# A change to a kernel

A Trainium2 kernel in raw Bass. Each change is traced through the code before it is run; then its result is given, and at the end why.

## The inputs

From the reference program:

~~~python
kernel_name = 'mk_xattn_seq_d4_seqx_r8_01e98c'
~~~

The reference program's inputs, by name, type and shape:

~~~text
x: float32 [16, 128, 256]
ctx_1024: float32 [16, 128, 128]
pos_1xS: int32 [1, 128]
mask_BxS_ik0: int32 [16, 128]
mask_BxS2_bk0: bool [16, 128]
L0_xattn_W_mem: float32 [256, 128]
L0_xattn_W_gate: float32 [256, 512]
L0_xattn_b_gate: float32 [256]
L0_xattn_norm_w: float32 [256]
L1_xattn_ln_in_w: float32 [256]
L1_xattn_ln_post_attn_w: float32 [256]
L1_xattn_ln_post_cross_w: float32 [256]
L1_xattn_v_qkv: float32 [256, 768]
L1_xattn_l_qkv: float32 [256, 768]
L1_xattn_v_dense: float32 [256, 256]
L1_xattn_l_dense: float32 [256, 256]
L1_xattn_cq_w: float32 [256, 128]
L1_xattn_ckv_w: float32 [128, 256]
L1_xattn_cdense_w: float32 [128, 256]
L1_xattn_v_gate: float32 [256, 688]
L1_xattn_v_up: float32 [256, 688]
L1_xattn_v_down: float32 [688, 256]
L1_xattn_l_gate: float32 [256, 688]
L1_xattn_l_up: float32 [256, 688]
L1_xattn_l_down: float32 [688, 256]
L2_xattn_ln_q_g: float32 [256]
L2_xattn_ln_q_b: float32 [256]
L2_xattn_Wq: float32 [256, 1024]
L2_xattn_Wkv: float32 [128, 2048]
L2_xattn_Wo: float32 [1024, 256]
L2_xattn_attn_gate: float32 [1]
L2_xattn_ln_ff_g: float32 [256]
L2_xattn_ln_ff_b: float32 [256]
L2_xattn_W1: float32 [256, 1024]
L2_xattn_W2: float32 [1024, 256]
L2_xattn_ff_gate: float32 [1]
L3_xattn_ln_q_g: float32 [256]
L3_xattn_ln_q_b: float32 [256]
L3_xattn_Wq: float32 [256, 1024]
L3_xattn_Wkv: float32 [128, 2048]
L3_xattn_Wo: float32 [1024, 256]
L3_xattn_attn_gate: float32 [1]
L3_xattn_ln_ff_g: float32 [256]
L3_xattn_ln_ff_b: float32 [256]
L3_xattn_W1: float32 [256, 1024]
L3_xattn_W2: float32 [1024, 256]
L3_xattn_ff_gate: float32 [1]
~~~

## The kernel

This version passes the check below. Parts that the changes do not touch are left out, as marked.

~~~python
from contextlib import ExitStack
import numpy as np
import concourse.bass as bass
from concourse import mybir
F32 = mybir.dt.float32
BF16 = mybir.dt.bfloat16
I32 = mybir.dt.int32
U8 = mybir.dt.uint8
ALU = mybir.AluOpType
ACT = mybir.ActivationFunctionType
AX_X = mybir.AxisListType.X
P = 128
B = 16
D = 256
DC = D // P
ROWS = 2
UNITS = 2
ITERS = B // (ROWS * UNITS)
TOK = ROWS * P
BANKS = 8
BANK = 512
HEADS = 16
QUAD = 4
GROUPS = HEADS // QUAD
HD1 = D // HEADS
HDC = P // HEADS
HD2 = 64
INNER = HEADS * HD2
IC = INNER // P
EXPERTS = 2
FF1 = 688
F1C = -(-FF1 // P)
FF2 = 1024
F2C = FF2 // P
ROPE_BASE = 10000.0
# ... lines 36 to 42 stand in the diff
    table, at = {}, 0
    for name, chunks, width in parts:
# ... lines 45 to 50 left out
W1B, W1B_COLS = layout([("gate0", DC, F1C * P), ("up0", DC, F1C * P), ("gate1", DC, F1C * P),
                        ("up1", DC, F1C * P), ("down0", F1C, D), ("down1", F1C, D)])
W2A, W2A_COLS = layout([("q", DC, INNER), ("kv", 1, 2 * INNER), ("o", IC, D)])
W2B, W2B_COLS = layout([("w1", DC, FF2), ("w2", F2C, D)])
WA_COLS = max(W1A_COLS, W2A_COLS)
# ... lines 56 to 110 stand in the diff
    "out0": "tanh gated fused stats aggr square mean eps rstd",
    "norm_self": "stats aggr square mean eps pow rstd xn", "norm_mlp": "stats aggr square mean eps pow rstd xn",
# ... lines 113 to 164 stand in the diff
            return ctx.enter_context(nc.sbuf_tensor(name, shape, dt))
        sems = {}
        for kind, events in EVENTS.items():
            for e in events:
                sems[kind, e] = ctx.enter_context(nc.semaphore(f"{kind}_{e}"))
        def sem(name):
            return ctx.enter_context(nc.semaphore(name))
        consts_in = sem("consts_in")
        weights_att = sem("weights_att")
        weights_ff = sem("weights_ff")
        x_in = [sem(f"x_in{u}") for u in range(UNITS)]
# ... lines 176 to 181 left out
        zeroed = sem("zeroed")
        primed = sem("primed")
# ... lines 184 to 186 left out
        w_att = sb("w_att", [P, WA_COLS])
        w_ff = sb("w_ff", [P, WF_COLS])
# ... lines 189 to 191 left out
        hT = [sb(f"hT{u}", [P, EXPERTS * F1C * TOK]) for u in range(UNITS)]
        kbd = [sb(f"kbd{u}", [P, IC * ROWS * 2 * P]) for u in range(UNITS)]
# ... lines 194 to 201 stand in the diff
        stats = sb("stats", [P, UNITS, ROWS, 6])
        aggr = sb("aggr", [P, UNITS, ROWS, 2])
# ... lines 204 to 212 left out
        head_rows = sb("head_rows", [P, 8 + HEADS])
# ... lines 214 to 221 left out
        media = p_ring[2][0:1, :].bitcast(U8)
# ... lines 223 to 228 left out
        ps = [ctx.enter_context(nc.psum_tensor(f"bank{k}", [P, BANK], F32)) for k in range(BANKS)]
# ... lines 230 to 240 left out
        def v_view(kind, u):
            w = head_width(kind) + 1
            at = ROWS * HEADS * (HD1 + 1) if kind == "cross" else 0
            return v[u][:, at:at + ROWS * HEADS * w].rearrange("p (b h w) -> p b h w", b=ROWS, h=HEADS)
        class View:
            pass
        views = []
        for u in range(UNITS):
# ... lines 249 to 253 left out
            w.coT = h[:, 1792:2048]
            w.qT2 = h[:, 0:IC * TOK].rearrange("p (m t) -> p m t", m=IC)
# ... lines 256 to 261 stand in the diff
            w.mix = o[u][:, 512:1024].rearrange("p (b d) -> p b d", b=ROWS)
            w.z = o[u][:, 1024:1536].rearrange("p (b d) -> p b d", b=ROWS)
            w.fused = o[u][:, 1536:2048].rearrange("p (b d) -> p b d", b=ROWS)
# ... lines 265 to 271 stand in the diff
            at = {"self": b * D, "cross": 512 + b * P, "media": b * INNER}[kind] + (1024 if kind != "media" else 0)
            return o[u][:, at + g * QUAD * w:at + (g + 1) * QUAD * w].rearrange("p (h w) -> p h w", w=w)
        def rows(it, u):
            return bass.ds(it * (UNITS * ROWS) + u * ROWS, ROWS)
# ... lines 276 to 293 stand in the diff
        FF_LOADS = {0: 1, 2: 2, 4: 3, 6: 4}
        CTX_BEFORE = {0: 0, 1: ITERS, 3: 2 * ITERS, 5: 3 * ITERS}
        block = ctx.enter_context(nc.Block())
        @block.sync
        def _(sp):
            for dst, src in ((rope_tab, "rope_tab"), (token, "token"), (pos_i, "pos"), (tt, "tt"), (media, "media"),
                             (gates, "gates"), (ident, "ident"), (causal, "causal"), (head_rows, "head_rows"),
                             (vec, "vec"), (rows0, "rows0")):
                sp.dma_start(dst[:, :] if len(dst.shape) == 2 else dst[:, :, :], dram[src]).then_inc(consts_in, 16)
            sp.dma_start(w_ff[:, 0:W0_COLS], dram["w0"]).then_inc(weights_ff, 16)
            sp.dma_start(w_att[:, 0:W1A_COLS], dram["w1a"]).then_inc(weights_att, 16)
            for (kind, event), n in PRIME.items():
                if n:
                    sp.sem_inc(sems[kind, event], n)
            sp.sem_inc(primed, 1)
            def load_ctx(ph, it, u, reader):
# ... lines 310 to 340 stand in the diff
        @block.tensor
        def _(pe):
            def mm(dst, lhsT, rhs, first, last):
                return pe.matmul(dst, lhsT, rhs, start=first, stop=last)
            def done(ins, s):
                ins.then_inc(sems[s[0], "mm"], 1)
            def turn(s, dst_of, blocks):
                bank = ps[dst_of]
                for i, src in enumerate(blocks):
                    t = pe.transpose(bank[:, i * P:(i + 1) * P], src, ident[:])
                done(t, s)
# ... lines 352 to 418 left out
            def qkT(ph, it, s, bank):
                u, at = s[1], 0 if s[0] == "qT" else D
# ... lines 421 to 427 stand in the diff
                    wait(pe, ph, it, ("qT", u), "copied")
                    wait(pe, ph, it, ("kT", u), "copied")
                    mm(bank[:, :], ident16[:, :], causal16[:, :].unsqueeze(1).broadcast_to([P, QUAD, P]), True, False)
                    t = mm(bank[:, :], w.qT1[:, b, g // 2, :], w.k1[:, b, heads, :], False, True)
                elif kind == "cross":
                    wait(pe, ph, it, ("cq", u), "copied")
                    wait(pe, ph, it, ("ck", u), "copied")
                    t = mm(bank[:, :], w.cqT[:, b * P:(b + 1) * P], w.k1[:, b, heads, :], True, True)
                else:
                    wait(pe, ph, it, ("q2", u, g), "copied")
                    wait(pe, ph, it, ("k2", u, g), "copied")
                    settle(pe, "tensor")
                    mm(bank[:, :], ones16[0:1, :], media16[0:1, row(it, u, b), :].broadcast_to([1, QUAD, P]), True, False)
                    for m in (2 * g, 2 * g + 1):
                        half = (m % 2) * 2 * P
                        t = mm(bank[:, half:half + 2 * P], w.qT2[:, m, b * P:(b + 1) * P], w.k2[:, m, b, :, :],
# ... lines 444 to 460 stand in the diff
                u, b = s[1:]
                wait(pe, ph, it, s, "masked")
                turn(s, ph.bank[s], [xn[u][:, b, e, c * P:(c + 1) * P] for e in range(EXPERTS) for c in range(DC)])
            def dense(ph, it, s, bank):
                u = s[1]
                for b in range(ROWS):
                    wait(pe, ph, it, ("maskedT", u, b), "copied")
# ... lines 468 to 482 left out
            def ctx_here(ph, it, u):
                pe.wait_ge(ctx_in[u], it * 16 + 16 * (CTX_BEFORE[ph.index] + 1))
            def ck(ph, it, s, bank):
                u = s[1]
                ctx_here(ph, it, u)
                done(mm(bank[:, 0:TOK], weight(w_att, W1A, "ckv")[:, 0, 0:P], ctxT[u][:, :], True, True), s)
            def cv(ph, it, s, bank):
                u = s[1]
                for b in range(ROWS):
                    t = mm(bank[:, b * P:(b + 1) * P], ctxT[u][:, b * P:(b + 1) * P],
                           weight(w_att, W1A, "ckv")[:, 0, P:2 * P], True, True)
# ... lines 494 to 501 stand in the diff
                wait(pe, ph, it, ("coT", u), "copied")
                for b in range(ROWS):
# ... lines 504 to 506 left out
            def hidden1(ph, it, s, bank):
                u, e, j = s[1:]
                wait(pe, ph, it, ("xvT" if e == 0 else "xlT", u), "copied")
# ... lines 510 to 543 left out
            def v2(ph, it, s, bank):
                u, b, j = s[1:]
                at = INNER + j * BANK
                done(mm(bank[:, :], ctxT[u][:, b * P:(b + 1) * P], weight(w_att, W2A, "kv")[:, 0, at:at + BANK],
# ... lines 548 to 555 stand in the diff
                wait(pe, ph, it, ("oT2", u, ROWS - 1, 1), "copied")
# ... lines 557 to 561 left out
            def w1(ph, it, s, bank):
                u, j = s[1:]
                wait(pe, ph, it, ("nT", u), "copied")
# ... lines 565 to 578 left out
            stages = dict(memT=memT, mem=mem, score0=score0, turn0=turn0, mix0=mix0, mixT=mixT, gate0=gate0,
                          xvT=expertT, xlT=expertT, qk=qk, v1=v1, qT=qkT, kT=qkT, scores=scores, turn=turn_p,
                          values=values, maskedT=maskedT, dense=dense, nT=nT, cq=cq, ck=ck, cv=cv, coT=coT,
                          cdense=cdense, gate1=hidden1, up1=hidden1, down=down, q2=q2, k2=k2, v2=v2, oT2=oT2,
                          wo=wo, w1=w1, w2=w2)
            pe.wait_ge(consts_in, 16 * 11)
# ... lines 585 to 606 stand in the diff
                ins.then_inc(sems[s[0], event], 1)
            def copy(ph, it, s, dst, src):
                wait(dve, ph, it, s, "mm")
                done(dve.tensor_copy(dst, src), s, "copied")
            def mem(ph, it, s, bank):
# ... lines 612 to 640 left out
            def out0(ph, it, s, bank):
# ... lines 642 to 647 left out
                dve.wait_ge(x_in[u], it * 16 + 16)
                done(dve.scalar_tensor_tensor(out=w.fused, in0=w.z, scalar=0.5, in1=w.x0, op0=ALU.mult, op1=ALU.add),
                     s, "fused")
                wait(dve, ph, it, s, "fused")
                spread(ph, it, s, lambda b: w.fused[:, b, :])
            def norm(ph, it, s, bank):
                u = s[1]
# ... lines 655 to 661 stand in the diff
                    x_b = x_all[:, row(it, u, b), :]
                    if s[0] in ("norm_self", "norm_mlp"):
                        for e in range(EXPERTS):
# ... lines 665 to 671 left out
            def qk(ph, it, s, bank):
# ... lines 673 to 681 left out
                dve.tensor_tensor(by_sin[:, :, 0:half], heads[:, :, half:HD1],
# ... lines 683 to 715 stand in the diff
                done(dve.reciprocal(rinv[:, i % 2, :], r[:, :, w - 1]), s, "rinv")
                wait(dve, ph, it, s, "rinv")
# ... lines 718 to 720 left out
            def dense(ph, it, s, bank):
# ... lines 722 to 724 left out
                done(dve.tensor_tensor(x_u, bank[:, :].rearrange("p (b d) -> p b d", b=ROWS), x_u, ALU.add), s, "added")
# ... lines 726 to 739 left out
            def end(ph, it, s, bank):
                u = s[1]
                x_u = x_all[:, rows(it, u), :]
                if ph.index == 0:
                    wait(dve, ph, it, ("out0", u), "rstd")
                    for b in range(ROWS):
                        t = dve.scalar_tensor_tensor(out=x_all[:, row(it, u, b), :], in0=views[u].fused[:, b:b + 1, :],
# ... lines 747 to 753 stand in the diff
                    t = dve.tensor_tensor(x_u, r, x_u, ALU.add)
                else:
                    n = {("wo", 2): 0, ("w2", 2): 1, ("wo", 3): 2, ("w2", 3): 3}[job[0], ph.layer]
                    t = dve.scalar_tensor_tensor(out=x_u, in0=r, scalar=tgates[:, n:n + 1], in1=x_u,
# ... lines 758 to 764 stand in the diff
            dve.wait_ge(setup_v, 1)
            dve.tensor_scalar(pos_f[:, 1, :], pos_f[:, 0, :], 0.0, float(P), ALU.is_lt, ALU.mult).then_inc(setup_v, 1)
# ... lines 767 to 778 left out
            dve.tensor_scalar(media16[:, :, :], media[:, :].rearrange("p (b t) -> p b t", b=B), 0.0, MASKED,
                              ALU.is_equal, ALU.mult).then_inc(setup_v, 1)
# ... lines 781 to 786 left out
            dve.wait_ge(setup_pe, 1)
# ... lines 788 to 801 stand in the diff
                ins.then_inc(sems[s[0], event], 1)
            def copy(ph, it, s, dst, src, scale=1.0, event="copied", func=ACT.Copy):
                wait(act, ph, it, s, "mm")
                done(act.activation(dst, src, func, scale=scale), s, event)
            def memT(ph, it, s, bank):
# ... lines 807 to 830 left out
            def v1(ph, it, s, bank):
                copy(ph, it, s, v_view("self", s[1])[:, :, :, 0:HD1],
                     bank[:, :].rearrange("p (b h d) -> p b h d", b=ROWS, h=HEADS))
# ... lines 834 to 848 stand in the diff
                     bank[:, :].rearrange("p (e c t) -> p e c t", e=EXPERTS, c=DC))
            def nT(ph, it, s, bank):
# ... lines 851 to 886 left out
            def w1(ph, it, s, bank):
                u, j = s[1:]
# ... lines 889 to 906 stand in the diff
                ins.then_inc(sems[s[0], event], 1)
            def to_rstd(ph, it, s, bank):
# ... lines 909 to 929 left out
            def qk(ph, it, s, bank):
                u, b = s[1:]
                wait(pool, ph, it, s, "halves")
# ... lines 933 to 960 stand in the diff
    if rows_to > k:
# ... lines 962 to 994 left out
    kinds = a["mask_BxS_ik0"].T
# ... lines 996 to 1009 left out
    given, dram = {}, {}
# ... lines 1011 to 1013 left out
        dram[name] = nc.dram_tensor(f"in_{name}", array.shape, mybir.dt.from_np(array.dtype), kind="ExternalInput").ap()
# ... lines 1015 to 1018 left out
~~~

## The check

Each version is built for the chip and then run in the instruction-level simulator with its race detector on. The run must end, and the outputs must be finite and agree with the reference within bounds. A version can fail by a data race, a semaphore race, a deadlock, NaN or inf, wrong values, a read of memory that it has not written, or a refusal by the build. The simulator fills memory that was never written with NaN and refuses most reads of bytes that still belong to an earlier tile. The race detector takes semaphore waits and drains, with what follows from them, as order. Queue order serves between TensorE's matmuls and transposes, except in the row-tile case below; on another engine it does not order a compute instruction's write after an earlier compute instruction's read, whatever the distance. It also counts as data races, when nothing orders them, two engines on one PSUM bank and 32-partition quadrant, reads included; two matmuls from different row tiles of one tiling mode into one bank and quadrant; and two Pool instructions in which different Q7 cores both read or both write the same 16 partitions, the cores being counted from each operand's start partition. A wait on an engine's compute instruction covers its earlier compute instructions. Most reads of SBUF or PSUM bytes last written under another tensor's name are refused, padding included.

## Change 1, to the kernel above

~~~diff
--- before.py
+++ after.py
@@ -36,7 +36,8 @@
 EPS_RMS = 1e-6
 EPS_LN = 1e-5
 MASKED = -(2.0 ** 100)
-P_RING = 3
+P_RING = 4
+PT_RING = 2
 SKEW_T = 2
 SKEW_O = 3
 def layout(parts):
@@ -56,55 +57,87 @@
 WF_COLS = max(W0_COLS, W1B_COLS, W2B_COLS)
 VEC = {n: DC * i for i, n in enumerate(
     ["self_w", "cross_w", "mlp_w", "q_g2", "q_b2", "ff_g2", "ff_b2", "q_g3", "q_b3", "ff_g3", "ff_b3"])}
-def both(*kinds):
-    return [(k, u) for k in kinds for u in range(UNITS)]
-def attention_order(kind):
-    groups = [(u, b, g) for u in range(UNITS) for b in range(ROWS) for g in range(GROUPS)]
-    steps = []
+A_, B_ = range(UNITS)
+def here(*steps):
+    return [(s, 0) for s in steps]
+def ahead(*steps):
+    return [(s, 1) for s in steps]
+def attention(streams):
+    groups = [(kind, u, b, g) for kind, u in streams for b in range(ROWS) for g in range(GROUPS)]
+    slots = []
     for i in range(len(groups) + SKEW_O):
+        slot = []
         if i < len(groups):
-            steps.append(("scores", kind, i) + groups[i])
+            slot += here(("scores",) + groups[i])
         if 0 <= i - SKEW_T < len(groups):
-            steps.append(("turn", kind, i - SKEW_T) + groups[i - SKEW_T])
+            slot += here(("turn",) + groups[i - SKEW_T])
         if 0 <= i - SKEW_O < len(groups):
-            steps.append(("values", kind, i - SKEW_O) + groups[i - SKEW_O])
-    return steps
+            slot += here(("values",) + groups[i - SKEW_O])
+        slots.append(slot)
+    return slots
+def weave(slots, *sides):
+    filled = [list(slot) for slot in slots]
+    for steps, first, last in sides:
+        n = last - first + 1
+        for i, s in enumerate(steps):
+            filled[first + i * n // len(steps)].append(s)
+    return [s for slot in filled for s in slot]
 def steps_memory():
-    return both("load", "memT", "mem", "score0", "turn0", "mix0", "mixT", "gate0", "out0", "end")
+    def first(u):
+        return [(k, u) for k in ("memT", "mem", "score0", "turn0", "mix0")]
+    def second(u):
+        return [(k, u) for k in ("mixT", "gate0", "out0", "end")]
+    return (weave([here(s) for s in second(A_)], (here(*first(B_)), 0, 3))
+            + weave([here(s) for s in second(B_)], (ahead(*first(A_)), 0, 3)))
 def steps_self():
-    s = both("load", "norm_self", "xvT", "xlT")
-    for u in range(UNITS):
-        s += [("qk", u, 0), ("qk", u, 1), ("v1", u)]
-    s += both("qT", "kT")
-    s += attention_order("self")
-    for u in range(UNITS):
-        s += [("maskedT", u, 0), ("maskedT", u, 1)]
-    s += both("dense")
-    s += both("norm_cross", "nT", "cq", "ck", "cv")
-    s += attention_order("cross")
-    s += both("coT", "cdense", "end")
-    return s
+    def pre(u):
+        return [("xvT", u), ("xlT", u), ("qk", u, 0), ("qk", u, 1), ("v1", u), ("kT", u), ("qT", u)]
+    def mid(u):
+        return [("maskedT", u, 0), ("maskedT", u, 1), ("dense", u), ("norm_cross", u), ("ck", u), ("cv", u),
+                ("nT", u), ("cq", u)]
+    def tail(u):
+        return [("coT", u), ("cdense", u), ("end", u)]
+    n = ROWS * GROUPS
+    return weave(attention([("self", A_), ("self", B_), ("cross", A_), ("cross", B_)]),
+                 (here(*pre(B_)), 0, n - 2),
+                 (here(*mid(A_)), n + SKEW_O, 2 * n - 2),
+                 (here(*mid(B_)), 2 * n + SKEW_O, 3 * n - 2),
+                 (here(*tail(A_)), 3 * n + SKEW_O, 3 * n + SKEW_O + 2),
+                 (ahead(("norm_self", A_), ("norm_self", B_)), 3 * n, 3 * n + 1),
+                 (ahead(*pre(A_)), 3 * n + SKEW_O + 2, 4 * n + SKEW_O - 1),
+                 (here(*tail(B_)), 4 * n + SKEW_O - 1, 4 * n + SKEW_O - 1))
 def steps_mlp1():
-    s = both("norm_mlp", "xvT", "xlT")
-    for u in range(UNITS):
-        for e in range(EXPERTS):
-            for j in range(F1C // 2):
-                s += [("gate1", u, e, j), ("up1", u, e, j)]
-    return s + both("down", "end")
+    def hidden(u):
+        return [(k, u, e, j) for e in range(EXPERTS) for j in range(F1C // 2) for k in ("gate1", "up1")]
+    h = len(hidden(A_))
+    return weave([here(s) for s in hidden(A_) + hidden(B_) + [("down", A_), ("down", B_)]],
+                 (here(("xvT", B_), ("xlT", B_)), 0, h - 4),
+                 (ahead(("norm_mlp", A_), ("norm_mlp", B_)), h, h + 2),
+                 (here(("end", A_)), 2 * h + 1, 2 * h + 1),
+                 (ahead(("xvT", A_), ("xlT", A_)), 2 * h, 2 * h),
+                 (here(("end", B_)), 2 * h + 1, 2 * h + 1))
 def steps_attn2():
-    s = both("load", "norm_q", "nT")
-    for u in range(UNITS):
-        s += [("q2", u, j) for j in range(IC // 2)] + [("k2", u, j) for j in range(IC // 2)]
-        s += [("v2", u, b, j) for b in range(ROWS) for j in range(2)]
-    s += attention_order("media")
-    for u in range(UNITS):
-        s += [("oT2", u, b, j) for b in range(ROWS) for j in range(2)]
-    return s + both("wo", "end")
+    def pre(u):
+        return ([("nT", u)] + [("k2", u, j) for j in range(IC // 2)]
+                + [("v2", u, b, j) for b in range(ROWS) for j in range(2)] + [("q2", u, j) for j in range(IC // 2)])
+    def tail(u):
+        return [("oT2", u, b, j) for b in range(ROWS) for j in range(2)] + [("wo", u), ("end", u)]
+    n = ROWS * GROUPS
+    return weave(attention([("media", A_), ("media", B_)]),
+                 (here(*pre(B_)), 0, n - 2),
+                 (here(*tail(A_)), n + SKEW_O, n + SKEW_O + 2),
+                 (ahead(("norm_q", A_), ("norm_q", B_)), n, n + 1),
+                 (ahead(*pre(A_)), n + SKEW_O + 2, 2 * n + SKEW_O - 1),
+                 (here(*tail(B_)), 2 * n + SKEW_O - 1, 2 * n + SKEW_O - 1))
 def steps_ff2():
-    s = both("norm_ff", "nT")
-    for u in range(UNITS):
-        s += [("w1", u, j) for j in range(F2C // 2)]
-    return s + both("w2", "end")
+    def hidden(u):
+        return [("w1", u, j) for j in range(F2C // 2)]
+    h = F2C // 2
+    return weave([here(s) for s in hidden(A_) + hidden(B_) + [("w2", A_), ("w2", B_)]],
+                 (here(("nT", B_)), 0, 0),
+                 (ahead(("norm_ff", A_), ("norm_ff", B_)), 1, h - 1),
+                 (ahead(("nT", A_)), 2 * h - 1, 2 * h - 1),
+                 (here(("end", A_), ("end", B_)), 2 * h + 1, 2 * h + 1))
 EVENTS = {
     "memT": "mm copied", "mem": "mm copied", "score0": "mm max exp", "turn0": "mm copied",
     "mix0": "mm rinv normed", "mixT": "mm copied", "gate0": "mm biased",
@@ -113,52 +146,62 @@
     "norm_cross": "stats aggr square mean eps rstd xn", "norm_q": "stats aggr eps rstd xn",
     "norm_ff": "stats aggr eps rstd xn",
     "xvT": "mm copied", "xlT": "mm copied", "qk": "mm halves sum", "v1": "mm copied", "qT": "mm copied",
-    "kT": "mm copied", "scores": "mm max exp", "turn": "mm copied", "values": "mm rinv normed",
-    "maskedT": "masked mm copied", "dense": "mm added", "nT": "mm copied", "cq": "mm copied", "ck": "mm copied",
+    "kT": "mm flat copied", "scores": "mm max exp", "turn": "mm copied", "values": "mm rinv normed",
+    "maskedT": "masked mm copied", "dense": "mm added", "nT": "mm copied", "cq": "mm copied", "ck": "mm flat copied",
     "cv": "mm copied", "coT": "mm copied", "cdense": "mm", "gate1": "mm silu", "up1": "mm h",
     "down": "mm", "q2": "mm copied", "k2": "mm copied", "v2": "mm copied", "oT2": "mm copied",
     "wo": "mm", "w1": "mm gelu", "w2": "mm", "end": "done",
 }
 EVENTS = {kind: events.split() for kind, events in EVENTS.items()}
-EMPTIED = {k: e[-1] for k, e in EVENTS.items()} | {"qk": "halves"}
+EMPTIED = {k: e[-1] for k, e in EVENTS.items()} | {"qk": "halves", "kT": "flat", "ck": "flat"}
 LAST = {"cdense", "down", "wo", "w2"}
 class Phase:
-    def __init__(self, index, layer, steps, before):
-        self.index, self.layer, self.steps = index, layer, steps
+    def __init__(self, index, layer, body, before):
+        self.index, self.layer, self.body = index, layer, body
+        self.prologue = [s for s, early in body if early]
+        self.own = [s for s, early in body if not early]
         self.of_kind, self.place = {}, {}
-        for s in steps:
+        for s in self.prologue + self.own:
             n = self.of_kind.get(s[0], 0)
             self.place[s] = n
             self.of_kind[s[0]] = n + 1
         self.base = dict(before)
         self.after = {k: before.get(k, 0) + ITERS * self.of_kind.get(k, 0) for k in {*before, *self.of_kind}}
-        jobs = [s for s in steps if "mm" in EVENTS.get(s[0], ())]
+        jobs = [s for s, _ in body if "mm" in EVENTS[s[0]]]
         self.bank = {s: i % BANKS for i, s in enumerate(jobs)}
-        last = {self.bank[s]: s for s in jobs}
-        self.held_by = {}
-        now = {}
-        for s in jobs:
-            k = self.bank[s]
-            self.held_by[s] = (now[k], 0) if k in now else (last[k], 1)
-            now[k] = s
-    def count(self, step, event, it, back=0):
+    def count(self, step, event, it):
         kind = step[0]
-        per = self.of_kind[kind]
         before = PRIME.get((kind, event), 0) + self.base.get(kind, 0)
-        return it * per + (before + self.place[step] + 1 - back * per)
+        return it * self.of_kind[kind] + (before + self.place[step] + 1)
     def earlier(self, step, n):
-        same = [s for s in self.steps if s[0] == step[0]]
+        same = sorted((s for s in self.place if s[0] == step[0]), key=self.place.get)
         at = self.place[step] - n
         return same[at % len(same)], -(at // len(same))
 PHASES = []
-for _layer, _steps in [(0, steps_memory()), (1, steps_self()), (1, steps_mlp1()), (2, steps_attn2()),
-                       (2, steps_ff2()), (3, steps_attn2()), (3, steps_ff2())]:
-    PHASES.append(Phase(len(PHASES), _layer, _steps, PHASES[-1].after if PHASES else {}))
+for _layer, _body in [(0, steps_memory()), (1, steps_self()), (1, steps_mlp1()), (2, steps_attn2()),
+                      (2, steps_ff2()), (3, steps_attn2()), (3, steps_ff2())]:
+    PHASES.append(Phase(len(PHASES), _layer, _body, PHASES[-1].after if PHASES else {}))
+def between(ph):
+    new = [(ph, 0, s) for s in ph.prologue] if ph else []
+    if ph is None or ph.index:
+        old = PHASES[ph.index - 1 if ph else -1]
+        done, out, places = 0, [], len(old.prologue)
+        for s, early in old.body:
+            if not early:
+                out.append((old, ITERS - 1, s))
+                continue
+            places -= 1
+            until = len(new) if not places else -(-len(new) * (len(old.prologue) - places) // len(old.prologue))
+            out += new[done:until]
+            done = until
+        return out
+    return new
 PRIME = {(k, EMPTIED[k]): max(ph.of_kind.get(k, 0) for ph in PHASES) for k in EVENTS}
 for _k in LAST:
     del PRIME[_k, "mm"]
-for _k in ("cv", "v2", "mem", "values"):
-    PRIME[_k, "mm"] = max(ph.of_kind.get(_k, 0) for ph in PHASES)
+for _k, _e in (("cv", "mm"), ("v2", "mm"), ("mem", "mm"), ("gate0", "mm"), ("out0", "fused"), ("kT", "copied"),
+               ("ck", "copied"), ("qk", "sum")):
+    PRIME[_k, _e] = max(ph.of_kind.get(_k, 0) for ph in PHASES)
 def build(nc, dram, out):
     with ExitStack() as ctx:
         def sb(name, shape, dt=F32):
@@ -194,8 +237,8 @@
         v = [sb(f"v{u}", [P, ROWS * HEADS * (HD2 + 1)]) for u in range(UNITS)]
         o = [sb(f"o{u}", [P, ROWS * INNER]) for u in range(UNITS)]
         p_ring = [sb(f"p{i}", [P, BANK]) for i in range(P_RING)]
-        pT_ring = [sb(f"pT{i}", [P, BANK]) for i in range(P_RING)]
-        nmax = sb("nmax", [P, P_RING + 1, QUAD])
+        pT_ring = [sb(f"pT{i}", [P, BANK]) for i in range(PT_RING)]
+        nmax = sb("nmax", [P, P_RING, QUAD])
         rinv = sb("rinv", [P, 2, QUAD])
         rsum0 = sb("rsum0", [P, UNITS, ROWS])
         rinv0 = sb("rinv0", [P, UNITS, ROWS])
@@ -256,6 +299,8 @@
             w.oT2 = w.qT2
             w.h1 = h[:, :].rearrange("p (e f t) -> p e f t", e=EXPERTS, f=F1C)
             w.h2 = h[:, 0:F2C * TOK].rearrange("p (f t) -> p f t", f=F2C)
+            w.k_flat = h[:, 512:1024]
+            w.ck_flat = h[:, 2048:2304]
             w.k1 = kbd[u][:, :].rearrange("p (b h t) -> p b h t", b=ROWS, h=HEADS)
             w.k2 = kbd[u][:, :].rearrange("p (m b s t) -> p m b s t", m=IC, b=ROWS, s=2)
             w.x0 = o[u][:, 0:512].rearrange("p (b d) -> p b d", b=ROWS)
@@ -265,7 +310,7 @@
             w.xT0 = h[:, 0:512].rearrange("p (c t) -> p c t", c=DC)
             w.memT = h[:, 512:1024].rearrange("p (c t) -> p c t", c=DC)
             w.mixT = h[:, 1024:1536].rearrange("p (b c t) -> p b c t", b=ROWS, c=DC)
-            w.mem = v[u][:, 0:512].rearrange("p (b d) -> p b d", b=ROWS)
+            w.mem = kbd[u][:, 0:512].rearrange("p (b d) -> p b d", b=ROWS)
             views.append(w)
         def out_of(kind, u, b, g):
             w = head_width(kind)
@@ -276,18 +321,25 @@
         def row(it, u, b):
             return bass.ds(it * (UNITS * ROWS) + (u * ROWS + b), 1)
         def wait(eng, ph, it, step, event, back=0):
-            eng.wait_ge(sems[step[0], event], ph.count(step, event, it, back))
+            eng.wait_ge(sems[step[0], event], ph.count(step, event, it - back))
         def settle(eng, name):
             eng.sem_inc(settled[name], 1)
-        def phase_start(eng, ph):
-            if ph.index:
-                eng.wait_ge(sems["end", "done"], PRIME["end", "done"] + ph.base["end"])
-            else:
-                eng.wait_ge(primed, 1)
-        def unit_free(eng, ph, it, u):
-            wait(eng, ph, it, ("end", u), "done", back=1)
-        def final(ph, s):
-            return [t for t in ph.steps if t[0] in (LAST | {"out0"}) and t[1] == s[1]][-1]
+        def final(ph, u):
+            return [s for s in ph.own if s[0] in LAST and s[1] == u][0]
+        def run(eng, stages, ready=None):
+            for ph in PHASES:
+                if ready:
+                    ready(ph)
+                for p, it, s in between(ph):
+                    if s[0] in stages:
+                        stages[s[0]](p, it, s, ps[p.bank[s]] if s in p.bank else None)
+                with eng.Fori(0, ITERS - 1) as it:
+                    for s, early in ph.body:
+                        if s[0] in stages:
+                            stages[s[0]](ph, it + early, s, ps[ph.bank[s]] if s in ph.bank else None)
+            for p, it, s in between(None):
+                if s[0] in stages:
+                    stages[s[0]](p, it, s, ps[p.bank[s]] if s in p.bank else None)
         VECTOR_SETUP = 17
         SCALAR_SETUP = 1
         ATT_LOADS = {1: 1, 3: 2, 5: 3}
@@ -310,31 +362,47 @@
                 wait(sp, ph, it, reader, "mm", back=1)
                 sp.dma_start(ctxT[u][:, :].rearrange("p (b t) -> p b t", b=ROWS),
                              dram["ctxT"][:, rows(it, u), :]).then_inc(ctx_in[u], 16)
+            def ended(ph):
+                wait(sp, ph, ITERS - 1, ("end", B_), "done")
             for ph in PHASES:
-                phase_start(sp, ph)
-                if ph.index == 1:
-                    sp.dma_start(w_ff[:, 0:W1B_COLS], dram["w1b"]).then_inc(weights_ff, 16)
-                if ph.index in (2, 4):
-                    sp.dma_start(w_att[:, 0:W2A_COLS], dram["w2a" if ph.index == 2 else "w3a"])\
-                      .then_inc(weights_att, 16)
-                if ph.index in (3, 5):
-                    sp.dma_start(w_ff[:, 0:W2B_COLS], dram["w2b" if ph.index == 3 else "w3b"])\
-                      .then_inc(weights_ff, 16)
-                if ph.index in (2, 4):
-                    continue
-                with sp.Fori(0, ITERS) as it:
-                    for u in range(UNITS):
-                        if ph.index == 0:
-                            unit_free(sp, ph, it, u)
-                            sp.dma_start(views[u].x0, dram["x"][:, rows(it, u), :]).then_inc(x_in[u], 16)
+                if ph.index == 0:
+                    with sp.Fori(0, ITERS) as it:
+                        for u in range(UNITS):
+                            wait(sp, ph, it, ("gate0", u), "mm", back=1)
                             sp.dma_start(views[u].xT0, dram["xT"][:, :, bass.ds(it * (UNITS * TOK) + u * TOK, TOK)])\
                               .then_inc(xT_in[u], 16)
                             load_ctx(ph, it, u, ("mem", u))
-                        elif ph.index == 1:
+                            wait(sp, ph, it, ("out0", u), "fused", back=1)
+                            sp.dma_start(views[u].x0, dram["x"][:, rows(it, u), :]).then_inc(x_in[u], 16)
+                if ph.index == 1:
+                    for u in range(UNITS):
+                        wait(sp, PHASES[0], ITERS - 1, ("mem", u), "mm")
+                        load_ctx(ph, 0, u, ("cv", u))
+                    ended(PHASES[0])
+                    sp.dma_start(w_ff[:, 0:W1B_COLS], dram["w1b"]).then_inc(weights_ff, 16)
+                    with sp.Fori(1, ITERS) as it:
+                        for u in range(UNITS):
                             load_ctx(ph, it, u, ("cv", u))
-                        elif ph.index in (3, 5):
-                            load_ctx(ph, it, u, ("v2", u, ROWS - 1, 1))
-                        else:
+                    ended(ph)
+                    sp.dma_start(w_att[:, 0:W2A_COLS], dram["w2a"]).then_inc(weights_att, 16)
+                if ph.index in (3, 5):
+                    reader = lambda u: ("v2", u, ROWS - 1, 1)
+                    for u in range(UNITS):
+                        before, last = (PHASES[1], ("cv", u)) if ph.index == 3 else (PHASES[3], reader(u))
+                        wait(sp, before, ITERS - 1, last, "mm")
+                        load_ctx(ph, 0, u, reader(u))
+                    ended(PHASES[ph.index - 1])
+                    sp.dma_start(w_ff[:, 0:W2B_COLS], dram["w2b" if ph.index == 3 else "w3b"])\
+                      .then_inc(weights_ff, 16)
+                    with sp.Fori(1, ITERS) as it:
+                        for u in range(UNITS):
+                            load_ctx(ph, it, u, reader(u))
+                    if ph.index == 3:
+                        ended(ph)
+                        sp.dma_start(w_att[:, 0:W2A_COLS], dram["w3a"]).then_inc(weights_att, 16)
+                if ph.index == 6:
+                    with sp.Fori(0, ITERS) as it:
+                        for u in range(UNITS):
                             wait(sp, ph, it, ("end", u), "done")
                             sp.dma_start(out[:, rows(it, u), :], x_all[:, rows(it, u), :]).then_inc(out_done, 16)
             sp.wait_ge(out_done, 16 * ITERS * UNITS)
@@ -421,7 +489,7 @@
                 wait(pe, ph, it, ("qk", u, ROWS - 1), "sum")
                 turn(s, ph.bank[s], [qk_of(u, b)[:, at + c * P:at + (c + 1) * P] for b in range(ROWS) for c in range(DC)])
             def scores(ph, it, s, bank):
-                kind, i, u, b, g = s[1:]
+                kind, u, b, g = s[1:]
                 w = views[u]
                 heads = slice(g * QUAD, (g + 1) * QUAD)
                 if kind == "self":
@@ -444,17 +512,16 @@
                                False, m % 2 == 1)
                 done(t, s)
             def turn_p(ph, it, s, bank):
-                i = s[2]
                 wait(pe, ph, it, ("scores",) + s[1:], "exp")
-                turn(s, ph.bank[s], [p_ring[i % P_RING][:, j * P:(j + 1) * P] for j in range(QUAD)])
+                turn(s, ph.bank[s], [p_ring[ph.place[s] % P_RING][:, j * P:(j + 1) * P] for j in range(QUAD)])
             def values(ph, it, s, bank):
-                kind, i, u, b, g = s[1:]
+                kind, u, b, g = s[1:]
                 wait(pe, ph, it, ("turn",) + s[1:], "copied")
                 if (b, g) == (0, 0):
                     wait(pe, ph, it, {"self": ("v1", u), "cross": ("cv", u), "media": ("v2", u, ROWS - 1, 1)}[kind], "copied")
                 w = head_width(kind) + 1
                 for j in range(QUAD):
-                    t = mm(bank[:, j * w:(j + 1) * w], pT_ring[i % P_RING][:, j * P:(j + 1) * P],
+                    t = mm(bank[:, j * w:(j + 1) * w], pT_ring[ph.place[s] % PT_RING][:, j * P:(j + 1) * P],
                            v_view(kind, u)[:, b, g * QUAD + j, :], True, True)
                 done(t, s)
             def maskedT(ph, it, s, bank):
@@ -494,8 +561,7 @@
                 done(t, s)
             def coT(ph, it, s, bank):
                 u = s[1]
-                wait(pe, ph, it, ("values", "cross", UNITS * ROWS * GROUPS - 1 - (UNITS - 1 - u) * ROWS * GROUPS,
-                                  u, ROWS - 1, GROUPS - 1), "normed")
+                wait(pe, ph, it, ("values", "cross", u, ROWS - 1, GROUPS - 1), "normed")
                 turn(s, ph.bank[s], [o[u][:, 1536 + b * P:1536 + (b + 1) * P] for b in range(ROWS)])
             def cdense(ph, it, s, bank):
                 u = s[1]
@@ -548,8 +614,7 @@
                         True, True), s)
             def oT2(ph, it, s, bank):
                 u, b, j = s[1:]
-                i = (u * ROWS + b) * GROUPS + GROUPS - 1
-                wait(pe, ph, it, ("values", "media", i, u, b, GROUPS - 1), "normed")
+                wait(pe, ph, it, ("values", "media", u, b, GROUPS - 1), "normed")
                 turn(s, ph.bank[s], [o[u][:, b * INNER + m * P:b * INNER + (m + 1) * P] for m in range(4 * j, 4 * j + 4)])
             def wo(ph, it, s, bank):
                 u = s[1]
@@ -585,22 +650,47 @@
             pe.wait_ge(setup_v, 5)
             pe.matmul(ps[0][:, 0:2 * HD1], pos_hot, rope_tab[:], start=True, stop=True).then_inc(setup_pe, 1)
             pe.wait_ge(setup_v, VECTOR_SETUP)
+            pe.wait_ge(primed, 1)
+            holder = {}
+            def job(ph, it, s):
+                k = ph.bank[s]
+                if k in holder:
+                    p, when, held = holder[k]
+                    if held[0] in LAST:
+                        held = ("end", held[1])
+                    wait(pe, p, when, held, EMPTIED[held[0]])
+                    if s[0] == "scores" and held[0] in ("q2", "k2"):
+                        settle(pe, "tensor")
+                stages[s[0]](ph, it, s, ps[k])
+                holder[k] = (ph, it, s)
+            def apart(ph, it, s):
+                if s not in ph.bank:
+                    return
+                if s in ph.prologue and it == 0 and s == [t for t in ph.prologue if t in ph.bank][0]:
+                    if ph.index in ATT_LOADS:
+                        pe.wait_ge(weights_att, 16 * ATT_LOADS[ph.index])
+                        pe.wait_ge(zeroed, 1 if ph.index == 1 else 2)
+                    else:
+                        pe.wait_ge(weights_ff, 16 * FF_LOADS[ph.index])
+                job(ph, it, s)
             for ph in PHASES:
-                phase_start(pe, ph)
-                if ph.index in ATT_LOADS:
-                    pe.wait_ge(weights_att, 16 * ATT_LOADS[ph.index])
-                    if ph.index < 5:
-                        pe.wait_ge(zeroed, 1 if ph.index == 1 else 2)
-                else:
-                    pe.wait_ge(weights_ff, 16 * FF_LOADS[ph.index])
-                with pe.Fori(0, ITERS) as it:
-                    for s in ph.steps:
+                for p, when, s in between(ph):
+                    apart(p, when, s)
+                for k, (p, when, s) in holder.items():
+                    if s[0] in LAST:
+                        s = ("end", s[1])
+                        if (s, 0) in p.body and p is ph:
+                            continue
+                    wait(pe, p, when, s, EMPTIED[s[0]])
+                left = {ph.bank[s]: (s, early) for s, early in ph.body if s in ph.bank}
+                with pe.Fori(0, ITERS - 1) as it:
+                    holder = {k: (ph, it + (early - 1), s) for k, (s, early) in left.items()}
+                    for s, early in ph.body:
                         if s in ph.bank:
-                            prev, back = ph.held_by[s]
-                            if prev[0] in LAST:
-                                prev = ("end", prev[1])
-                            wait(pe, ph, it, prev, EMPTIED[prev[0]], back)
-                            stages[s[0]](ph, it, s, ps[ph.bank[s]])
+                            job(ph, it + early, s)
+                holder = {k: (ph, ITERS - 2 + early, s) for k, (s, early) in left.items()}
+            for p, when, s in between(None):
+                apart(p, when, s)
         @block.vector
         def _(dve):
             def done(ins, s, event):
@@ -655,7 +745,7 @@
                 if s[0] == "norm_cross":
                     wait(dve, ph, it, ("dense", u), "added")
                 else:
-                    unit_free(dve, ph, it, u)
+                    wait(dve, PHASES[ph.index - 1], it, ("end", u), "done")
                 spread(ph, it, s, lambda b: x_all[:, row(it, u, b), :])
                 wait(dve, ph, it, s, "rstd")
                 for b in range(ROWS):
@@ -683,33 +773,15 @@
                                   rope[:, 1:2, 0:half].broadcast_to([P, n, half]), ALU.mult)
                 done(dve.tensor_tensor(by_sin[:, :, half:HD1], heads[:, :, 0:half],
                                        rope[:, 1:2, half:HD1].broadcast_to([P, n, half]), ALU.mult), s, "halves")
-            def kT(ph, it, s, bank):
-                u = s[1]
+            def scores(ph, it, s, bank):
                 wait(dve, ph, it, s, "mm")
-                k = P // HD1
-                for b in range(ROWS):
-                    t = dve.tensor_tensor(
-                        views[u].k1[:, b, :, :].rearrange("p (c h) t -> p c h t", c=DC),
-                        bank[:, b * D:(b + 1) * D].rearrange("p (c t) -> p c t", c=DC).unsqueeze(2).broadcast_to([P, DC, k, P]),
-                        head_rows[:, 0:k].unsqueeze(1).unsqueeze(3).broadcast_to([P, DC, k, P]), ALU.mult)
-                done(t, s, "copied")
-            def ck(ph, it, s, bank):
-                u = s[1]
-                wait(dve, ph, it, s, "mm")
-                for b in range(ROWS):
-                    t = dve.tensor_tensor(
-                        views[u].k1[:, b, :, :], bank[:, b * P:(b + 1) * P].unsqueeze(1).broadcast_to([P, HEADS, P]),
-                        head_rows[:, 8:8 + HEADS].unsqueeze(2).broadcast_to([P, HEADS, P]), ALU.mult)
-                done(t, s, "copied")
-            def scores(ph, it, s, bank):
-                i = s[2]
-                wait(dve, ph, it, s, "mm")
-                done(dve.tensor_reduce(nmax[:, i % (P_RING + 1), :], bank[:, :].rearrange("p (h t) -> p h t", h=QUAD),
+                done(dve.tensor_reduce(nmax[:, ph.place[s] % P_RING, :], bank[:, :].rearrange("p (h t) -> p h t", h=QUAD),
                                        AX_X, ALU.max, negate=True), s, "max")
             def turn(ph, it, s, bank):
-                copy(ph, it, s, pT_ring[s[2] % P_RING][:, :], bank[:, :])
+                copy(ph, it, s, pT_ring[ph.place[s] % PT_RING][:, :], bank[:, :])
             def values(ph, it, s, bank):
-                kind, i, u, b, g = s[1:]
+                kind, u, b, g = s[1:]
+                i = ph.place[s]
                 w = head_width(kind) + 1
                 r = bank[:, 0:QUAD * w].rearrange("p (h w) -> p h w", w=w)
                 wait(dve, ph, it, s, "mm")
@@ -747,7 +819,7 @@
                                                      scalar=rstd[:, u, b, 0:1], in1=rows0[:, 1:2, :],
                                                      op0=ALU.mult, op1=ALU.mult)
                     return done(t, s, "done")
-                job = final(ph, s)
+                job = final(ph, u)
                 wait(dve, ph, it, job, "mm")
                 r = ps[ph.bank[job]][:, :].rearrange("p (b d) -> p b d", b=ROWS)
                 if ph.layer == 1:
@@ -758,7 +830,7 @@
                                                  op0=ALU.mult, op1=ALU.add)
                 done(t, s, "done")
             stages = dict(mem=mem, score0=score0, mix0=mix0, gate0=gate0, out0=out0, norm_self=norm, norm_cross=norm,
-                          norm_mlp=norm, norm_q=norm, norm_ff=norm, qk=qk, kT=kT, ck=ck, scores=scores, turn=turn,
+                          norm_mlp=norm, norm_q=norm, norm_ff=norm, qk=qk, scores=scores, turn=turn,
                           values=values, dense=dense, up1=up1, k2=k2, end=end)
             dve.wait_ge(consts_in, 16 * 11)
             dve.tensor_copy(pos_f[:, 0, :], pos_i[:, :]).then_inc(setup_v, 1)
@@ -788,14 +860,11 @@
             dve.tensor_copy(rope[:, :, :], ps[0][:, 0:2 * HD1].rearrange("p (a d) -> p a d", a=2)).then_inc(setup_v, 1)
             dve.wait_ge(setup_v, VECTOR_SETUP)
             dve.wait_ge(setup_a, SCALAR_SETUP)
-            for ph in PHASES:
-                phase_start(dve, ph)
-                if ph.index == 3:
-                    dve.wait_ge(zeroed, 2)
-                with dve.Fori(0, ITERS) as it:
-                    for s in ph.steps:
-                        if s[0] in stages:
-                            stages[s[0]](ph, it, s, ps[ph.bank[s]] if s in ph.bank else None)
+            dve.wait_ge(primed, 1)
+            def ready(ph):
+                if ph.index in (1, 3):
+                    dve.wait_ge(zeroed, 1 if ph.index == 1 else 2)
+            run(dve, stages, ready)
         @block.scalar
         def _(act):
             def done(ins, s, event):
@@ -834,15 +903,21 @@
             def qT(ph, it, s, bank):
                 copy(ph, it, s, views[s[1]].qT1, bank[:, :].rearrange("p (b c t) -> p b c t", b=ROWS, c=DC), HD1 ** -0.5)
             def scores(ph, it, s, bank):
-                i = s[2]
+                i = ph.place[s]
                 wait(act, ph, it, s, "max")
                 before, back = ph.earlier(("turn",) + s[1:], P_RING)
                 wait(act, ph, it, before, "copied", back)
                 for j in range(QUAD):
                     part = slice(j * P, (j + 1) * P)
                     t = act.activation(p_ring[i % P_RING][:, part], bank[:, part], ACT.Exp,
-                                       bias=nmax[:, i % (P_RING + 1), j:j + 1])
+                                       bias=nmax[:, i % P_RING, j:j + 1])
                 done(t, s, "exp")
+            def kT(ph, it, s, bank):
+                wait(act, ph, it, s, "copied", back=1)
+                copy(ph, it, s, views[s[1]].k_flat, bank[:, :], event="flat")
+            def ck(ph, it, s, bank):
+                wait(act, ph, it, s, "copied", back=1)
+                copy(ph, it, s, views[s[1]].ck_flat, bank[:, 0:TOK], event="flat")
             def maskedT(ph, it, s, bank):
                 u, b = s[1:]
                 copy(ph, it, s, views[u].oT1[:, b, :, :, :],
@@ -889,18 +964,15 @@
                 copy(ph, it, s, views[u].h2[:, 2 * j:2 * j + 2, :], bank[:, :].rearrange("p (f t) -> p f t", f=2),
                      event="gelu", func=ACT.Gelu)
             stages = dict(memT=memT, score0=score0, turn0=turn0, mixT=mixT, out0=out0, xvT=expertT, xlT=expertT,
-                          v1=v1, qT=qT, scores=scores, maskedT=maskedT, nT=nT, cq=cq, cv=cv, coT=coT, gate1=gate1,
+                          v1=v1, qT=qT, kT=kT, ck=ck, scores=scores, maskedT=maskedT, nT=nT, cq=cq, cv=cv, coT=coT, gate1=gate1,
                           q2=q2, v2=v2, oT2=oT2, w1=w1)
             act.wait_ge(consts_in, 16 * 11)
             act.activation(tgates[:, :], gates[:, :], ACT.Tanh).then_inc(setup_a, 1)
-            for ph in PHASES:
-                phase_start(act, ph)
+            act.wait_ge(primed, 1)
+            def ready(ph):
                 if ph.index in (1, 3):
                     act.wait_ge(zeroed, 1 if ph.index == 1 else 2)
-                with act.Fori(0, ITERS) as it:
-                    for s in ph.steps:
-                        if s[0] in stages:
-                            stages[s[0]](ph, it, s, ps[ph.bank[s]] if s in ph.bank else None)
+            run(act, stages, ready)
         @block.gpsimd
         def _(pool):
             def done(ins, s, event):
@@ -933,28 +1005,45 @@
                 done(pool.tensor_tensor(qk_of(u, b), *rot_of(u, b), ALU.add), s, "sum")
             def maskedT(ph, it, s, bank):
                 u, b = s[1:]
-                i = (u * ROWS + b) * GROUPS + GROUPS - 1
-                wait(pool, ph, it, ("values", "self", i, u, b, GROUPS - 1), "normed")
+                wait(pool, ph, it, ("values", "self", u, b, GROUPS - 1), "normed")
                 done(pool.tensor_tensor(xn[u][:, b, :, :],
                                         o[u][:, 1024 + b * D:1024 + (b + 1) * D].unsqueeze(1).broadcast_to([P, EXPERTS, D]),
                                         vm_here[:, u, b, :].unsqueeze(2).broadcast_to([P, EXPERTS, D]), ALU.mult),
                      s, "masked")
-            stages = dict(out0=to_rstd, norm_self=to_rstd, norm_mlp=to_rstd, norm_cross=to_rstd, norm_q=to_rstd,
+            def spread_keys(ph, it, s, flat, per_chunk, rows_of):
+                u = s[1]
+                wait(pool, ph, it, s, "flat")
+                for b in range(ROWS):
+                    chunks = HEADS // per_chunk
+                    dst = views[u].k1[:, b, :, :].rearrange("p (c h) t -> p c h t", c=chunks)
+                    src = flat[:, b * chunks * P:(b + 1) * chunks * P].rearrange("p (c t) -> p c t", c=chunks)
+                    for c in range(chunks):
+                        t = pool.tensor_tensor(dst[:, c, :, :], src[:, c:c + 1, :].broadcast_to([P, per_chunk, P]),
+                                               rows_of.unsqueeze(2).broadcast_to([P, per_chunk, P]), ALU.mult)
+                done(t, s, "copied")
+            def kT(ph, it, s, bank):
+                wait(pool, ph, it, ("scores", "cross", s[1], ROWS - 1, GROUPS - 1), "exp", back=1)
+                spread_keys(ph, it, s, views[s[1]].k_flat, P // HD1, head_rows[:, 0:P // HD1])
+            def ck(ph, it, s, bank):
+                wait(pool, ph, it, ("scores", "self", s[1], ROWS - 1, GROUPS - 1), "exp")
+                spread_keys(ph, it, s, views[s[1]].ck_flat, HEADS, head_rows[:, 8:8 + HEADS])
+            stages = dict(kT=kT, ck=ck, out0=to_rstd, norm_self=to_rstd, norm_mlp=to_rstd, norm_cross=to_rstd, norm_q=to_rstd,
                           norm_ff=to_rstd, qk=qk, maskedT=maskedT)
             pool.wait_ge(setup_v, VECTOR_SETUP)
-            for ph in PHASES:
-                phase_start(pool, ph)
-                if ph.index in (1, 3):
+            pool.wait_ge(primed, 1)
+            def ready(ph):
+                if ph.index == 0:
                     for u in range(UNITS):
-                        for kind in (("self", "cross") if ph.index == 1 else ("media",)):
+                        for kind in ("self", "cross"):
                             t = pool.memset(v_view(kind, u)[:, :, :, head_width(kind)], 1.0)
-                        if ph.index == 3:
-                            t = pool.memset(kbd[u][:, :], 0.0)
                     t.then_inc(zeroed, 1)
-                with pool.Fori(0, ITERS) as it:
-                    for s in ph.steps:
-                        if s[0] in stages:
-                            stages[s[0]](ph, it, s, None)
+                if ph.index == 3:
+                    wait(pool, PHASES[1], ITERS - 1, ("end", B_), "done")
+                    for u in range(UNITS):
+                        pool.memset(v_view("media", u)[:, :, :, HD2], 1.0)
+                        t = pool.memset(kbd[u][:, :], 0.0)
+                    t.then_inc(zeroed, 1)
+            run(pool, stages, ready)
 def by_chunk(w, rows_to=None):
     k, n = w.shape
     rows_to = rows_to or k
~~~

### Trace

1. Hunks in order.
- Constants: `P_RING` becomes 4, `PT_RING = 2` is new.
- Step lists: each becomes a body of (step, early) pairs; early steps belong to trip it+1.
- `EVENTS`, `EMPTIED`: `kT` and `ck` gain "flat".
- `Phase`, `between`, `PRIME`: counts go by place, prologue first; old last trip and new prologue are interleaved; new primes.
- `nmax`, `pT_ring` sizes; new views `k_flat`, `ck_flat`; `w.mem` moves from `v` to `kbd`.
- `phase_start` and `unit_free` go; `run` arrives.
- SP: loads reordered around `ended`.
- PE: `holder` replaces `held_by`; ring slots use `ph.place`.
- DVE: norms wait on the previous phase's "end"; `kT`, `ck` leave it.
- ACT: `kT`, `ck` flat copies. Pool: `spread_keys` and earlier memsets.

2. Space. `p_ring` gains one [128,512] fp32 tensor and `pT_ring` loses one, so growth there is zero. `nmax` was `P_RING + 1` = 4 slots and is still 4. The flat views lie within `hT`, whose width is 2*6*256 = 3072 columns. No growth.

3. Do counts match the order of increments? In `steps_self`, `xvT` runs A(0) in the prologue, B(0) in slot 0, then early A(1) in slot 29. Places are A = 0 and B = 1, so the order is A0, B0, A1, B1, as `count` expects. `norm_self` is wholly early. `nT` in `steps_ff2` runs B at slot 0 and early A at slot 2h-1 = 7. With ITERS = 4 the loop has 3 trips, and `between` issues own trip 3. Counts agree.

4. Does a new norm deadlock at a phase boundary? The first `norm_mlp` falls at slot 24 of phase 1's last trip, before `end(A,3)`. Its wait is `wait(dve, PHASES[ph.index - 1], it, ("end", u), "done")` with it = 0, which asks only for `end(A,0)`, done three trips earlier. No deadlock.

5. Rings. `p_ring`: exp i waits for turn i-4 copied; for phase 3 place 0, `earlier` gives place 12 with back 1, count -16+32+128+13 = 157, and phase 1 leaves 32+128 = 160. Met. `pT_ring`: DVE turn i writes slot i%2 after its transpose; values i-2 runs on PE in slot i+1 and turn i in slot i+2, so turn i's "mm" covers the earlier reader. `nmax`: scores i on PE follow turn i-3, which waited for exp i-3. All close.

6. Pool `kT`, `ck`. Operands are SBUF, so the ban on Pool touching PSUM in the Trainium skill's PSUM page is kept: ACT moves the bank to `k_flat` first. Could `k1` be overwritten while scores read it? `kT` waits for cross scores' "exp" with back=1, and `ck` for self scores' "exp"; each follows the matmul. For trip 0 the primed 32 meets the wait, and "flat" follows PE's `kT` job, which follows the `mix0` reads of `w.mem` in `kbd`. The flat reuse is guarded by `wait(act, ph, it, s, "copied", back=1)`. The remaining `h` layout is left out.

7. SP and weights. `w1b` goes in after `ended(PHASES[0])`, `w2a` after phase 1, `w2b` after phase 2, `w3a` after phase 3, `w3b` after phase 4. PE waits by `ATT_LOADS` and `FF_LOADS` at each prologue's first bank job. SP's order contains no wait on a later load. Closed.

8. PSUM holders. Each job waits for its bank's previous holder, with "end" standing for the `LAST` kinds. Most of those waits name steps earlier in the common order, and no cycle shows. At loop entry the dictionary is reset after waits on the old holders, except for an "end" in the same phase, which is not a live case there. Closed.

9. Who protects `xn[u]`, now that norm no longer waits for the unit's previous "end"? Its readers are the PE transposes in `nT`, `xvT`, `xlT` and `maskedT`; `xn[u]` has one copy per unit, with no trip index.
- Phase 1: `norm_self` sits at slots 24 and 25. DVE has already passed cross scores B(0,0), whose "mm" covers `nT(B)` on PE. Safe.
- Phase 2: `norm_mlp` sits from slot h, after DVE's `up1(A)` steps, whose "mm" covers `xvT(B)` and `xlT(B)` at slots up to h-4. Safe.
- Phases 3 and 5: `norm_q` sits at slots 8 and 9, after DVE's media scores of those slots. `nT(B)` is at slot 0. Safe.

10. Phases 4 and 6: h = F2C//2 = 4. The body is w1(A,0), nT(B); w1(A,1), early norm_ff(A); w1(A,2), early norm_ff(B); and so on, then w2 and the ends. DVE's `stages` hold neither `w1` nor `nT` nor `w2`. So DVE's trip 0 is: norm_ff(A,1), norm_ff(B,1), end(A,0), end(B,0).

For unit B, `norm_ff(B,1)` writes `xn[B]`. PE reads `xn[B]` of trip 0 in `nT(B,0)`, inside the same loop trip. DVE's printed waits before that write are PHASES[3] `end(B,1)`, satisfied before this loop, and its own "rstd". The "rstd" comes from Pool, fed by DVE statistics; neither has a printed wait on PE's `nT(B,0)`.

11. Could an earlier DVE wait cover it? The last DVE wait on PE is phase 3's `end(B,3)`, on `wo(B,3)`'s "mm". PE issues `nT(B,0)` after that, in the new loop. In trip 1 the last is `end(B,0)` on `w2(B,0)`, while `nT(B,1)` is issued in trip 1 after it. So trips 0, 1 and 2 all lack the order. Unit A is covered: `nT(A,1)` comes at slot 7, before w2(A,0) at slot 8, and DVE's `end(A,0)` waits for that matmul before `norm_ff(A,2)`.

12. Could lines 665 to 671 or `spread` hold such a wait? They are left out and unchanged. In the old code `unit_free` waited for the unit's previous "end", which covered the readers, so none was needed there. The printed waits give none. The reverse edge, `nT` waiting for "xn", orders only the read after the trip's own write. The semaphores are counted with >=, so DVE running ahead does not block PE.

13. Weighing. The write of `xn[B]` by `norm_ff(B, it+1)` against PE's read in `nT(B, it)` is unordered on every schedule, first at phase 4, loop trip 0. If the overwrite came first, values would be wrong too, but the detector reports the missing order regardless of timing. No build refusal or deadlock appeared earlier. The forecast is a data race; the remaining doubt lies in the left-out norm lines.

Verdict before the run: it fails with a data race (chance of passing: 13 in 100).

### Result

The version failed with a data race.

~~~text
RaceCondition: Single-core race (core 0)
WRITE(xn1) without proper synchronization with prior op READ(xn1) which is PE instruction #3762, but this WRITE is only synchronized with PE instructions through #3757.
Prior Instruction I-3788 :  PE Matmult wait:S[norm_ff_xn]>=R[PE_tmp_3785] out=[dt.float32@bank1_set:[[512, 128], [1, 128]]] in=[dt.float32@ident_set:[[128, 128], [1, 128]], dt.float32@xn1_set:[[1024, 128], [1, 128]]] start_tensor_calc=True stop_tensor_calc=True is_transpose=True tile_size=(128, 128) tile_position=(0, 0) 
Current Instruction I-7246 : DVE TensorScalarPtr wait:S[norm_ff_rstd]>=R[DVE_tmp_7239] out=[dt.float32@xn1_set:[[1024, 128], [1, 256]]] in=[dt.float32@x_all_set:R[DVE_tmp_7228][[4096, 128], [1, 256]], dt.float32@aggr_set+4:[[8, 128], [1, 1]], dt.float32@rstd_set+4:[[8, 128], [1, 1]]] op0=AluOpType.subtract reverse0=False op1=AluOpType.mult reverse1=False apply_transpose=False is_tensor_scalar_addr=False is_scalar_tensor_tensor=False is_tensor_tensor_scan=False negate_second_output=False 
~~~

## Trying a fix

Steps 10 and 11 find this fault. In the message the WRITE of xn1 is DVE's `norm_ff` of unit B, I-7246. The READ is PE #3762, I-3788, the `nT` transpose waiting for `norm_ff_xn`. DVE is synchronized with PE only through #3757. The handoff to phase 5 repeats the slip with `norm_q`. There `between` also uses these early places for `nT(A)` and `q2(A)`.

~~~diff
--- before.py
+++ after.py
@@ -136,6 +136,6 @@
     return weave([here(s) for s in hidden(A_) + hidden(B_) + [("w2", A_), ("w2", B_)]],
                  (here(("nT", B_)), 0, 0),
-                 (ahead(("norm_ff", A_), ("norm_ff", B_)), 1, h - 1),
-                 (ahead(("nT", A_)), 2 * h - 1, 2 * h - 1),
+                 (ahead(("norm_ff", A_), ("norm_ff", B_)), h, h + 1),
+                 (ahead(("nT", A_)), 2 * h, 2 * h),
                  (here(("end", A_), ("end", B_)), 2 * h + 1, 2 * h + 1))
 EVENTS = {
@@ -747,4 +747,6 @@
                 else:
                     wait(dve, PHASES[ph.index - 1], it, ("end", u), "done")
+                    if s[0] in ("norm_q", "norm_ff"):
+                        wait(dve, ph, it, ("nT", u), "mm", back=1)
                 spread(ph, it, s, lambda b: x_all[:, row(it, u, b), :])
                 wait(dve, ph, it, s, "rstd")
~~~

The wait names the last transpose of the same unit; at trip 0 its count lands on the previous phase's last. That transpose always stands earlier in the step order, so no deadlock shows. The moved places keep phase 5's `nT(A)` behind phase 4's `w1(A)` and its `q2(A)` behind `w2(A)`, which reads the same `hT` columns. The doubt is a further hazard in later phases or left-out layout. Chance of passing: 77 in 100.

The patched version passed the check.

The run confirms the patched version as a whole, by its check only; it was not run on a chip. The wait cures the fault with a real order from transpose to write. One sentence of the try is too narrow: in phase 3 the wait's trip-0 count lands on phase 1's last `nT`, since phase 2 has none. The two moved placements were not tested alone. They give up placing `norm_ff` between the `w1` jobs of unit A, and `nT` of A before `w2` of A. That `nT(A)` in phase 5 needed the move rests on its left-out destination; `q2(A)` and `w2(A)` share printed `hT` columns.

## Why change 1 failed

The check's rule decides the case: a write on one engine after a read on another needs a semaphore wait that reaches the reader. Before the change, `unit_free` gave it, waiting for the same phase's previous "end", after `w2` and so after the transposes. A chip can be harmed: the Trainium skill's "The Big Picture" calls unsynced concurrent access to the same memory a real hazard. Whether PE lags enough is not run.

The trace in hindsight. Steps 10 and 11 decided it. The recount agrees: h = 4, norms in slots 1 and 2, `nT` of A at slot 7 ahead of `w2` at slot 8. The ring count 157 against 160 also holds. Step 12 rested partly on left-out lines 665 to 671; the message settles that no wait there covered the transpose.

Step 9's "Safe" is false for phase 5's first `norm_q` of B, and step 6 left the `h` layout open; neither followed what `between` places in phase 4's last own trip. With the first placements, the last five steps of phase 5's prologue, `q2` of A among them, fall at slot 7. By the printed views `q2` of A then fills `qT2`, columns 0 to 2047 of `hT`, while `w2` of A, which reads `h2` in the same columns, is still to be issued; the lines of that write and that read are left out. `norm_q` of B falls at slot 1, after `nT` of B in slot 0, with no wait between. The patched version covers both; neither was seen failing in a run.

To carry over. When software pipelining moves a producer ahead of the previous trip's end and swaps the same-phase wait for a previous-phase one, check for each single-copy buffer that the writing engine still has a wait reaching the last reader, most of all in phases where that engine has no other work. Where early places also carry the next phase's prologue, check every step that can land there.
